# A change to a kernel

A Trainium2 kernel in Tile. Each change is traced through the code before it is run; then its result is given, and at the end why.

## The inputs

From the reference program:

~~~python
kernel_name = 'mk_seq_preln_d2_jaxref_r8_5ddeb3'
~~~

The reference program's inputs, by name, type and shape:

~~~text
L0_attn_hidden_states: float32 [2, 1024, 128]
L0_attn_q_w: float32 [128, 128]
L0_attn_k_w: float32 [128, 128]
L0_attn_v_w: float32 [128, 128]
L0_attn_b_w: float32 [128, 4]
L0_attn_qc_w: float32 [128, 1, 4]
L0_attn_kc_w: float32 [128, 1, 4]
L0_attn_vc_w: float32 [128, 1, 4]
L0_attn_fir_w1: float32 [128, 1, 1]
L0_attn_fir_w3: float32 [128, 1, 3]
L0_attn_fir_w7: float32 [128, 1, 7]
L0_attn_fir_w31: float32 [128, 1, 31]
L0_attn_mlp_w1: float32 [224, 128]
L0_attn_mlp_b1: float32 [128]
L0_attn_mlp_w2: float32 [128, 24]
L0_attn_mlp_b2: float32 [24]
L0_attn_gate_log_temp: float32 [4]
L0_attn_onorm_w: float32 [32]
L0_attn_o_w: float32 [128, 128]
L0_ffn_router_w: float32 [8, 128]
L0_ffn_router_b: float32 [8]
L0_ffn_gate_w: float32 [8, 512, 128]
L0_ffn_up_w: float32 [8, 512, 128]
L0_ffn_down_w: float32 [8, 128, 512]
L1_attn_Wq: float32 [128, 128]
L1_attn_bq: float32 [128]
L1_attn_Wk: float32 [128, 128]
L1_attn_bk: float32 [128]
L1_attn_Wv: float32 [128, 128]
L1_attn_bv: float32 [128]
L1_attn_Wo: float32 [128, 128]
L1_attn_bo: float32 [128]
L1_ffn_Wr: float32 [8, 128]
L1_ffn_W1: float32 [8, 128, 512]
L1_ffn_b1: float32 [8, 512]
L1_ffn_Wo: float32 [512, 128]
L1_ffn_bo: float32 [128]
L1_ffn_gamma: float32 [128]
L1_ffn_beta: float32 [128]
~~~

## The kernel

This version passes the check below. Parts that the changes do not touch are left out, as marked.

~~~python
import math
from contextlib import ExitStack
import numpy as np
import concourse.bass as bass
import concourse.tile as tile
from concourse import mybir
from concourse._compat import with_exitstack
from concourse.masks import make_identity
F32 = mybir.dt.float32
BF16 = mybir.dt.bfloat16
I32 = mybir.dt.int32
AF = mybir.ActivationFunctionType
ALU = mybir.AluOpType
AX = mybir.AxisListType
PSUM = bass.MemoryType.PSUM
DRAM = bass.MemoryType.DRAM
P = 128
B = 2
L = 1024
T = B * L
NT = T // P
NTB = L // P
C = 32
NC_ = L // C
H = 4
NE = 8
FF = 512
NT0 = 2 * NT + NE - 1 + 1
NT1 = NT + NE - 1
PADROW = 2 * T
WCOLS = {}
CCOLS = {}
def _cols(table, spec):
    o = 0
    for n, w in spec:
        table[n] = (o, o + w)
        o += w
    return o
NW = _cols(WCOLS, [
# ... lines 40 to 49 left out
NCST = _cols(CCOLS, [
# ... lines 51 to 54 left out
def mixer_moe_kernel(ctx, tc, x_d, w_d, w2_d, taps_d, cst_d, rope_d, toep_d, wf0_d, wf1_d, out_d, dbg=None):
    nc = tc.nc
    dbg = dbg or {}
    def dump(name, ap):
        if name in dbg:
            nc.sync.dma_start(out=dbg[name], in_=ap)
    uid = [0]
    def nm(s):
        uid[0] += 1
        return f"{s}_{uid[0]}"
    cp = ctx.enter_context(tc.tile_pool(name="cp", bufs=1))
    sm = ctx.enter_context(tc.tile_pool(name="sm", bufs=4))
    dr = ctx.enter_context(tc.tile_pool(name="dr", bufs=1, space=DRAM))
    xs = cp.tile([P, NT, P], F32, name="xs")
# ... lines 69 to 73 left out
    wt = cp.tile([P, NW], F32, name="wt")
    nc.scalar.dma_start(out=wt, in_=w_d)
    cst = cp.tile([P, NCST], F32, name="cst")
    nc.scalar.dma_start(out=cst, in_=cst_d)
    ident = cp.tile([P, P], F32, name="ident")
    make_identity(nc, ident)
    ones = cp.tile([P, P], F32, name="ones")
    nc.gpsimd.memset(ones, 1.0)
    def W(n):
        a, z = WCOLS[n]
        return (wt if n in W0 else wt2[0])[:, a:z]
    def K(n):
        a, z = CCOLS[n]
        return cst[:, a:z]
    def rsqrt(pool, v, shape, scale, eps, iters=3):
        a = pool.tile(shape, F32, tag="rsa", name=nm("rsa"))
        y = pool.tile(shape, F32, tag="rsy", name=nm("rsy"))
        t = pool.tile(shape, F32, tag="rst", name=nm("rst"))
        nc.vector.tensor_scalar(a, v, scale, eps, ALU.mult, ALU.add)
        nc.vector.tensor_scalar(y.bitcast(I32), a.bitcast(I32), -0.5, float(0x5F3759DF), ALU.mult, ALU.add)
        for _ in range(iters):
            nc.vector.scalar_tensor_tensor(t, a, -0.5, y, ALU.mult, ALU.mult)
            nc.vector.tensor_tensor(t, t, y, ALU.mult)
            nc.vector.scalar_tensor_tensor(y, t, 1.5, y, ALU.add, ALU.mult)
        return y
    def layernorm(src, dst, n, eps=1e-5):
        st = sm.tile([P, n, 6], F32, tag="bnst", name=nm("bnst"))
        mv = sm.tile([P, n, 2], F32, tag="bnmv", name=nm("bnmv"))
        for i in range(n):
            nc.vector.bn_stats(st[:, i, :], src[:, i, :])
        for i in range(n):
            nc.vector.bn_aggr(mv[:, i, :], st[:, i, :])
        r = rsqrt(sm, mv[:, :, 1], [P, n], 1.0, eps)
        for i in range(n):
            nc.vector.tensor_scalar(dst[:, i, :], src[:, i, :], mv[:, i, 0:1], r[:, i:i + 1],
                                    ALU.subtract, ALU.mult)
    def transpose4(pp, tag, src, i0, dst):
        ps = pp.tile([P, 512], F32, tag=tag, name=nm("tps"))
        for j in range(4):
            nc.tensor.transpose(ps[:, j * P:(j + 1) * P], src[:, i0 + j, :], ident)
        nc.scalar.copy(dst, ps)
    G = NTB * H
    with ExitStack() as l0:
        lp = l0.enter_context(tc.tile_pool(name="l0p", bufs=1))
        pp = l0.enter_context(tc.tile_pool(name="l0ps", bufs=3, space=PSUM))
        wk = l0.enter_context(tc.tile_pool(name="l0w", bufs=1))
        def big(tag, shape=None):
            return wk.tile(shape or [P, L], F32, tag=tag, name=nm(tag))
        def bank(name, tag="mm"):
            return pp.tile([P, 512], F32, tag=tag, name=nm(name))
        def tok(t):
            return t.rearrange("p (i c) -> p i c", c=P)
        def grp(t):
            return t.rearrange("p (g d) -> p g d", d=C)
        def bcg(a_, n=C):
            return a_.rearrange("p i h -> p (i h)").unsqueeze(2).to_broadcast([P, G, n])
        wtap = lp.tile([P, 3, 4, P], F32, name="wtap")
# ... lines 131 to 133 left out
        hT = [lp.tile([P, L + 4], F32, name=f"hT{b}") for b in range(B)]
        vo = lp.tile([P, 2, NT, P], F32, name="vo")
        fird = dr.tile([T, H, 4, C], F32, name="fird")
        rq = [lp.tile([P, 2, NTB, H], F32, name=f"rq{b}") for b in range(B)]
        beta = [lp.tile([P, NTB, H], F32, name=f"beta{b}") for b in range(B)]
        zero = lp.tile([P, P], F32, name="zero")
        nc.gpsimd.memset(zero, 0.0)
        NBD = 2
        bd = [wk.tile([P, 16, P], F32, bufs=1, name=f"bd{i}") for i in range(NBD)]
# ... lines 143 to 145 left out
        def block_diag(src):
            t = bd[bdi[0] % NBD]
            bdi[0] += 1
            for h in range(4):
                sl = slice(32 * h, 32 * h + 32)
                nc.scalar.copy(t[sl, :, sl], src[sl])
            return t
        fx = ExitStack()
        fp = fx.enter_context(tc.tile_pool(name="fir", bufs=1))
        v64 = fp.tile([P, 2, B, NC_, C], F32, name="v64")
        S = {0: {}, 1: {}}
        def stage_ln(b):
            h0 = big(f"tA{b}")
            layernorm(xs[:, b * NTB:(b + 1) * NTB, :], tok(h0), NTB)
            nc.gpsimd.memset(hT[b][:, 0:4], 0.0)
            for g in range(2):
                transpose4(pp, "mm", tok(h0), 4 * g, hT[b][:, 4 + 512 * g:4 + 512 * (g + 1)])
        def project(b, a_, tag):
            cm = big(tag)
            for g in range(2):
                ps = bank("pps")
                for j in range(4):
                    o = 512 * g + 1 + j
                    nc.tensor.matmul(ps, wtap[:, a_, j, :], hT[b][:, o:o + 512], start=(j == 0), stop=(j == 3))
                nc.scalar.activation(cm[:, 512 * g:512 * g + 512], ps, AF.Silu)
            return cm
        def stage_qk(b):
            s = S[b]
            ck = project(b, 1, f"tC{b}")
            sqs = [big(f"tE{b}"), big(f"afT{b}")]
            nc.scalar.activation(sqs[0], ck, AF.Square)
            kt = big(f"tD{b}")
            for g in range(2):
                transpose4(pp, "mm", tok(ck), 4 * g, kt[:, 512 * g:512 * g + 512])
            cq = project(b, 0, f"cq{b}")
            nc.scalar.activation(sqs[1], cq, AF.Square)
            ps = bank("pn")
            for j in range(4):
                for n, (w_, src, o) in enumerate(((K("hk"), sqs[0], 0), (W("bw"), hT[b], 4), (K("hq"), sqs[1], 0))):
                    nc.tensor.matmul(ps[32 * j:32 * j + 32, 0:256], w_, src[:, o + 256 * j:o + 256 * (j + 1)],
                                     start=(n == 0), stop=(n == 2), tile_position=(0, 32 * j))
            pnc = big(f"tA{b}")[:, 0:256]
            nc.scalar.copy(pnc, ps[:, 0:256])
            ps = bank("pnt")
            for i in range(2):
                nc.tensor.transpose(ps[:, P * i:P * (i + 1)], pnc[:, P * i:P * (i + 1)], ident)
            pn = ps[:, 0:256].rearrange("p (i j z) -> p j i z", i=2, z=32)
            tb = lp.tile([P, NTB, H], F32, tag="tb", bufs=1, name=nm("tb"))
            v4 = lambda t: t.rearrange("p (j i) h -> p j i h", i=2)
            nc.scalar.activation(v4(tb), pn[:, :, :, 8:12], AF.Tanh, scale=0.5)
            n2 = lp.tile([P, 2, NTB, H], F32, tag="n2", bufs=1, name=nm("n2"))
            for a_ in range(2):
                nc.vector.tensor_copy(v4(n2[:, a_]), pn[:, :, :, 4 * a_:4 * a_ + 4])
            r = rsqrt(sm, n2, [P, 2, NTB, H], 1.0, 1e-6)
            nc.vector.tensor_copy(rq[b], r)
            nc.vector.tensor_scalar(beta[b], tb, 0.5, 0.5, ALU.mult, ALU.add)
            brk = lp.tile([P, NTB, H], F32, name=nm("brk"))
            nc.vector.tensor_tensor(brk, rq[b][:, 1], beta[b], ALU.mult)
            s.update(q=cq, k=ck, kt=kt, brk=brk)
        def stage_a(b):
            s = S[b]
            ck, cq, kt, brk, rk2 = s["k"], s["q"], s["kt"], s["brk"], rq[b][:, 1]
            kn = s["kn"] = big(f"kn{b}")
            nc.vector.tensor_tensor(grp(kn), grp(kt), bcg(rk2), ALU.mult)
            at = big(f"tA{b}")
            kds = []
            for g in range(2):
                ps = bank("knt")
                for j in range(4):
                    nc.tensor.transpose(ps[:, j * P:(j + 1) * P], tok(kn)[:, 4 * g + j, :], ident)
                kds.append(block_diag(ps.rearrange("p (c t) -> p c t", t=C)))
            def inner(src, g):
                ps = bank("pa")
                for c in range(16):
                    c4 = c % 4
                    o = (16 * g + c) * C
                    nc.tensor.matmul(tok(ps)[32 * c4:32 * c4 + 32, c // 4, :], src[:, o:o + C], kds[g][:, c, :],
                                     start=True, stop=True, tile_position=(0, 32 * c4))
                return grp(ps)
            for g in range(2):
                gs = slice(16 * g, 16 * g + 16)
                nc.vector.tensor_tensor(grp(at)[:, gs, :], inner(ck, g), bcg(brk)[:, gs, :], ALU.mult)
                nc.gpsimd.tensor_tensor(grp(at)[:, gs, :], grp(at)[:, gs, :],
                                        K("mask")[:, :C].unsqueeze(1).to_broadcast([P, 16, C]), ALU.mult)
            kb = big(f"tE{b}")
            nc.gpsimd.tensor_tensor(grp(kb), grp(kt), bcg(brk), ALU.mult)
            af = big(f"tD{b}")
            for g in range(2):
                gs = slice(16 * g, 16 * g + 16)
                nc.vector.tensor_tensor(grp(af)[:, gs, :], inner(cq, g),
                                        K("mask")[:, C:].unsqueeze(1).to_broadcast([P, 16, C]), ALU.mult)
            s.update(at=at, af=af, kb=kb)
        def stage_v(b):
            cv = project(b, 2, f"tB{b}")
            vH = big(f"uT{b}")
            nc.vector.transpose(vH, cv)
            for h in range(H):
                h2, r = h // 2, h % 2
                hs = slice(32 * h, 32 * h + 32)
                nc.sync.dma_start(out=v64[64 * r + 32:64 * r + 64, h2, b].rearrange("p c d -> p (c d)"), in_=vH[hs])
                nc.sync.dma_start(out=v64[64 * r:64 * r + 32, h2, b, 1:].rearrange("p c d -> p (c d)"),
                                  in_=vH[hs, :L - C])
            for r in range(2):
                nc.gpsimd.memset(v64[64 * r:64 * r + 32, :, b, 0, :], 0.0)
            vt = vo[:, 1, b * NTB:(b + 1) * NTB, :]
            for g in range(2):
                transpose4(pp, "mm", tok(cv), 4 * g, vt[:, 4 * g:4 * g + 4, :].rearrange("p i c -> p (i c)"))
            vb = S[b]["vb"] = big(f"tB{b}")
            nc.gpsimd.tensor_tensor(grp(vb), vt.rearrange("p i (h d) -> p (i h) d", d=C), bcg(beta[b]), ALU.mult)
        def stage_inv(b):
            s = S[b]
            tm = big(f"tC{b}", [P, C, C])
            nc.vector.transpose(tm.rearrange("p i j -> p j i"), grp(s["at"]).rearrange("p g j -> p j g"))
            nc.vector.memset(tm.rearrange("p i j -> p (i j)")[:, 0::C + 1], 1.0)
            tp = big(f"tA{b}")
            for k in range(1, C - 1):
                n = C - 1 - k
                tv = tp[:, :n * k].rearrange("p (i j) -> p i j", j=k)
                nc.vector.tensor_tensor(tv, tm[:, k + 1:, k:k + 1].to_broadcast([P, n, k]),
                                        tm[:, k:k + 1, 0:k].to_broadcast([P, n, k]), ALU.mult)
                nc.vector.tensor_tensor(tm[:, k + 1:, 0:k], tm[:, k + 1:, 0:k], tv, ALU.add)
            tt = s["tt"] = big(f"tA{b}")
            nc.vector.transpose(grp(tt).rearrange("p g i -> p i g"), tm)
            s["afT"] = big(f"afT{b}")
            nc.vector.transpose(s["afT"], s["af"])
        def stage_uw(b):
            s = S[b]
            uT, wT = s["uT"], s["wT"] = big(f"uT{b}"), big(f"wT{b}")
            for g in range(2):
                tb = block_diag(grp(s["tt"])[:, 16 * g:16 * g + 16, :])
                hs = slice(512 * g, 512 * g + 512)
                for src in ("vb", "kb"):
                    ps = bank("pu", "uo")
                    for i in range(4):
                        for h in range(H):
                            o = (4 * g + i) * P + 32 * h
                            nc.tensor.matmul(tok(ps)[32 * h:32 * h + 32, i, :], s[src][:, o:o + C], tb[:, 4 * i + h, :],
                                             start=True, stop=True, tile_position=(0, 32 * h))
                    if src == "vb":
                        nc.scalar.copy(uT[:, hs], ps)
                    else:
                        nc.scalar.activation(wT[:, hs], ps, AF.Copy, scale=-1.0)
            s["uh"] = uT
        fos = []
        def fir(n):
            h2, q = n // 8, n % 8
            if q == 0:
                fos.append(fp.tile([P, C, 4, C], F32, tag="fo", name=nm("fo")))
            fo = fos[h2]
            if q % 2 == 0:
                tz_[0] = fp.tile([P, 8, P], F32, tag="tz", bufs=2, name=nm("tz"))
                nc.sync.dma_start(out=tz_[0], in_=toep_d[:, h2, 4 * q:4 * q + 8, :])
            ps = bank("fps")
            for dd in range(4):
                for r in range(2):
                    rs = slice(64 * r, 64 * r + 64)
                    nc.tensor.matmul(ps[rs, P * dd:P * dd + P],
                                     v64[rs, h2, :, :, 4 * q + dd].rearrange("p b c -> p (b c)"),
                                     tz_[0][rs, 4 * (q % 2) + dd, :], start=True, stop=True,
                                     tile_position=(64 * r, 64 * r))
            nc.scalar.copy(fo[:, :, :, 4 * q:4 * q + 4].rearrange("p t f d -> p d f t"),
                           ps.rearrange("p (d f t) -> p d f t", d=4, f=4))
            if q == 7:
                for r in range(2):
                    nc.sync.dma_start(
                        out=fird.rearrange("(c t) h f d -> h c t (f d)", t=C)[2 * h2 + r],
                        in_=fo[64 * r:64 * r + 64].rearrange("p t f d -> p t (f d)"))
        tz_ = [None]
        spsum = {b: pp.tile([P, P], F32, tag=f"sps{b}", bufs=1, name=f"sps{b}") for b in range(B)}
        sbd = {b: [lp.tile([P, P], F32, name=f"S{b}_{i}") for i in range(8)] for b in range(B)}
        for b in range(B):
            nc.gpsimd.memset(sbd[b][0], 0.0)
            nc.tensor.matmul(spsum[b], zero, zero, start=True, stop=True)
        def scan(b, c):
            s = S[b]
            g, c4 = c // 4, c % 4
            rs = slice(32 * c4, 32 * c4 + 32)
            cs = slice(c * C, c * C + C)
            if c4 == 0:
                s["ups"] = bank("ups", "uo")[:, 0:P]
                nc.tensor.matmul(s["ups"], s["uT"][:, g * P:(g + 1) * P], ident, start=True, stop=True)
            ups = s["ups"]
            if c > 0:
                nc.tensor.matmul(ups[rs, :], s["wT"][:, cs], sbd[b][c % 8], start=False, stop=True,
                                 skip_group_check=True, tile_position=(0, 32 * c4))
            nc.scalar.copy(s["uh"][rs, g * P:(g + 1) * P], ups[rs, :])
            if c < NC_ - 1:
                for h in range(H):
                    o = g * P + 32 * h
                    nc.tensor.matmul(spsum[b][32 * h:32 * h + 32, 32 * h:32 * h + 32], s["kn"][rs, o:o + C],
                                     s["uh"][rs, o:o + C], start=False, stop=True, skip_group_check=True,
                                     tile_position=(32 * c4, 32 * h))
                nc.scalar.copy(sbd[b][(c + 1) % 8], spsum[b])
        def outputs(b, g):
            s = S[b]
            ops = bank("ops")[:, 0:P]
            for c4 in range(4):
                c = 4 * g + c4
                nc.tensor.matmul(ops[32 * c4:32 * c4 + 32, :], s["q"][:, c * C:c * C + C], sbd[b][c % 8],
                                 start=True, stop=True, tile_position=(0, 32 * c4))
            for h in range(H):
                for c4 in range(4):
                    rs = slice(32 * c4, 32 * c4 + 32)
                    o = g * P + 32 * h
                    nc.tensor.matmul(ops[rs, 32 * h:32 * h + 32], s["afT"][rs, o:o + C], s["uh"][rs, o:o + C],
                                     start=False, stop=True, skip_group_check=True, tile_position=(32 * c4, 32 * c4))
            nc.scalar.copy(vo[:, 0, b * NTB + g, :], ops)
        LAG = 12
        stage_ln(0), stage_ln(1)
        stage_qk(0), stage_v(0), stage_a(0)
        stage_qk(1), stage_inv(0), stage_v(1), stage_a(1), stage_uw(0)
        def scan_step(b, c):
            if c < NC_:
                scan(b, c)
            if c % 4 == 0 and 0 < c <= NC_:
                outputs(b, c // 4 - 1)
        for c in range(LAG):
            scan_step(0, c)
            if c < 8:
                fir(2 * c), fir(2 * c + 1)
        stage_inv(1), stage_uw(1)
        for c in range(LAG, NC_ + LAG + 1):
            scan_step(0, c)
            scan_step(1, c - LAG)
        fx.close()
        tmpi = lp.tile([P, H], F32, name="tmpi")
        t0 = sm.tile([P, H], F32, tag="s1", name="t0")
        t1 = sm.tile([P, H], F32, tag="s1", name="t1")
        nc.vector.tensor_scalar(t0, W("glt"), -1.0, None, ALU.mult)
        nc.vector.tensor_tensor(t0, t0, W("glt"), ALU.min)
        nc.scalar.activation(t0, t0, AF.Exp)
        nc.scalar.activation(t0, t0, AF.Ln, bias=1.0)
        nc.vector.tensor_scalar(t1, W("glt"), 0.0, 0.5, ALU.max, ALU.add)
        nc.vector.tensor_tensor(t1, t1, t0, ALU.add)
        nc.vector.reciprocal(tmpi, t1)
        ows = lp.tile([P, P], F32, name="ows")
        nc.vector.tensor_scalar(ows, W("ow"), W("onw"), None, ALU.mult)
        lt = l0.enter_context(tc.tile_pool(name="l0z", bufs=1))
        fr, sm_, ab_, sd_ = {}, {}, {}, {}
        def branch(b, i):
            if i < 4:
                return fr[b].rearrange("p i h f d -> p f (i h) d")[:, i]
            return vo[:, i - 4, b * NTB:(b + 1) * NTB, :].rearrange("p i (h d) -> p (i h) d", d=C)
        def stats(b, i):
            z = branch(b, i)
            nc.vector.tensor_reduce(sm_[b][:, i, :], z, AX.X, ALU.add)
            mean = sm.tile([P, G], F32, tag="mean", name=nm("mean"))
            nc.vector.tensor_scalar(mean, sm_[b][:, i, :], 1.0 / C, None, ALU.mult)
            dv, sq = big(f"tC{b}" if i % 2 else f"tD{b}"), big(f"tE{b}")
            nc.gpsimd.tensor_tensor(grp(dv), z, mean.unsqueeze(2).to_broadcast([P, G, C]), ALU.subtract)
            nc.vector.tensor_reduce(ab_[b][:, i, :], z, AX.X, ALU.add, apply_absolute_value=True)
            nc.scalar.activation(sq, dv, AF.Square)
            nc.vector.tensor_reduce(sd_[b][:, i, :], grp(sq), AX.X, ALU.add)
        for b in range(B):
            fr[b] = lt.tile([P, NTB, H, 4, C], F32, tag="fr", bufs=2, name=nm("fr"))
            nc.sync.dma_start(out=fr[b].rearrange("p i h f d -> p i (h f d)"),
                              in_=fird[b * L:(b + 1) * L].rearrange("(i p) h f d -> p i (h f d)", p=P))
            sm_[b] = lp.tile([P, 6, G], F32, name=f"sum{b}")
            ab_[b] = lp.tile([P, 6, G], F32, name=f"abs{b}")
            sd_[b] = lp.tile([P, 6, G], F32, name=f"ssd{b}")
            for i in (5, 0, 1, 2, 3):
                stats(b, i)
        for b in range(B):
            z = branch(b, 4)
            nc.gpsimd.tensor_tensor(z, z, bcg(rq[b][:, 0]), ALU.mult)
            stats(b, 4)
            stt = big(f"tA{b}")[:, :NTB * 96].rearrange("p (i h s) -> p i h s", h=H, s=24)
            sv = stt.rearrange("p i h (r s) -> p r (i h) s", s=4)
            t2 = sm.tile([P, 6, G], F32, tag="t2", bufs=2, name=nm("t2"))
            nc.vector.tensor_scalar(sv[:, :, :, 0], sm_[b], 1.0 / C, None, ALU.mult)
            nc.vector.tensor_scalar(sv[:, :, :, 2], ab_[b], 1.0 / C, None, ALU.mult)
            nc.vector.tensor_tensor(t2, sm_[b], sv[:, :, :, 0], ALU.mult)
            nc.vector.tensor_tensor(t2, t2, sd_[b], ALU.add)
            nc.scalar.activation(sv[:, :, :, 1], sd_[b], AF.Sqrt, scale=1.0 / (C - 1))
            nc.scalar.activation(sv[:, :, :, 3], t2, AF.Sqrt)
            dump(f"stt{b}", stt)
            lg = sm.tile([P, NTB, H, 6], F32, tag="lg", bufs=2, name=nm("lg"))
            for g in range(2):
                ps = bank("sps")
                for j in range(4):
                    nc.tensor.transpose(ps[:96, j * P:(j + 1) * P],
                                        stt[:, 4 * g + j].rearrange("p h s -> p (h s)"), ident)
                sT = lt.tile([P, 512], F32, tag="sT", name=nm("sT"))
                nc.scalar.copy(sT[:96], ps[:96])
                hid = lt.tile([P, 512], F32, tag="hid", name=nm("hid"))
                ps = bank("hps")
                nc.tensor.matmul(ps, W("w1h"), hT[b][:, 4 + 512 * g:4 + 512 * g + 512], start=True, stop=False)
                nc.tensor.matmul(ps, W("w1s")[:96], sT[:96], start=False, stop=True)
                nc.scalar.activation(hid, ps, AF.Gelu, bias=W("b1"))
                ps = bank("lps")[:, :96].rearrange("p (i s) -> p i s", s=24)
                for j in range(4):
                    nc.tensor.matmul(ps[:, j], hid[:, j * P:(j + 1) * P], W("w2"), start=True, stop=True)
                nc.vector.tensor_tensor(lg[:, 4 * g:4 * g + 4].rearrange("p i h s -> p i (h s)"), ps,
                                        W("b2").unsqueeze(1).to_broadcast([P, 4, 24]), ALU.add)
            l6 = lg.rearrange("p i h s -> p (i h) s")
            mx = sm.tile([P, NTB, H], F32, tag="mx", name=nm("mx"))
            fmx = mx.rearrange("p i h -> p (i h)")
            nc.vector.tensor_reduce(fmx, l6, AX.X, ALU.max)
            nc.vector.tensor_tensor(l6, l6, bcg(mx, 6), ALU.subtract)
            nc.vector.tensor_tensor(lg, lg, tmpi.unsqueeze(1).unsqueeze(3).to_broadcast([P, NTB, H, 6]), ALU.mult)
            nc.scalar.activation(lg, lg, AF.Exp)
            nc.vector.tensor_reduce(fmx, l6, AX.X, ALU.add)
            nc.vector.reciprocal(mx, mx)
            nc.vector.tensor_tensor(l6, l6, bcg(mx, 6), ALU.mult)
            fu = big(f"tB{b}")
            for i in range(6):
                wb_ = l6[:, :, i:i + 1].to_broadcast([P, G, C])
                z = branch(b, i)
                if i == 0:
                    nc.vector.tensor_tensor(grp(fu), z, wb_, ALU.mult)
                else:
                    t = big(f"tC{b}" if i % 2 else f"tD{b}")
                    eng = nc.gpsimd if i % 2 else nc.vector
                    eng.tensor_tensor(grp(t), z, wb_, ALU.mult)
                    nc.vector.tensor_tensor(fu, fu, t, ALU.add)
            sq = big(f"tE{b}")
            nc.scalar.activation(sq, fu, AF.Square)
            ms = sm.tile([P, G], F32, tag="ms", name=nm("ms"))
            nc.vector.tensor_reduce(ms, grp(sq), AX.X, ALU.add)
            r = rsqrt(sm, ms, [P, G], 1.0 / C, 1e-5)
            nc.vector.tensor_tensor(grp(fu), grp(fu), r.unsqueeze(2).to_broadcast([P, G, C]), ALU.mult)
            for g in range(2):
                fT = lt.tile([P, 512], F32, tag="fT", name=nm("fT"))
                transpose4(pp, "mm", tok(fu), 4 * g, fT)
                ps = bank("ops")
                for j in range(4):
                    nc.tensor.matmul(ps[:, P * j:P * (j + 1)], fT[:, P * j:P * (j + 1)], ows, start=True, stop=True)
                xv = xs[:, b * NTB + 4 * g:b * NTB + 4 * g + 4, :]
                nc.vector.tensor_tensor(xv, xv, tok(ps), ALU.add)
        dump("br", vo)
    dump("x1", xs)
    cp2 = ctx.enter_context(tc.tile_pool(name="cp2", bufs=1))
    wt2[0] = cp2.tile([P, NW2], F32, name="wt2")
    nc.sync.dma_start(out=wt2[0], in_=w2_d)
    def route(rp, pp, lg, nk, nt):
        io8 = K("iota8")
        ohs, ms_ = [], []
        cur = lg
        for k in range(nk):
            m = rp.tile([P, NT], F32, name=nm("rm"))
            nc.vector.tensor_reduce(m, cur, AX.X, ALU.max)
            eq = rp.tile([P, NT, NE], F32, name=nm("req"))
            nc.vector.tensor_tensor(eq, cur, m.unsqueeze(2).to_broadcast([P, NT, NE]), ALU.is_ge)
            nc.vector.tensor_tensor(eq, eq, io8.unsqueeze(1).to_broadcast([P, NT, NE]), ALU.mult)
            e = rp.tile([P, NT], F32, name=nm("re"))
            nc.vector.tensor_reduce(e, eq, AX.X, ALU.min)
            oh = rp.tile([P, NT, NE], F32, name=nm("roh"))
            nc.vector.tensor_tensor(oh, io8.unsqueeze(1).to_broadcast([P, NT, NE]),
                                    e.unsqueeze(2).to_broadcast([P, NT, NE]), ALU.is_equal)
            if k + 1 < nk:
                nxt = rp.tile([P, NT, NE], F32, name=nm("rnx"))
                nc.vector.scalar_tensor_tensor(nxt, oh, -3.0e38, cur, ALU.mult, ALU.add)
                cur = nxt
            ohs.append(oh)
            ms_.append(m)
        gates = None
        if nk == 2:
            d = rp.tile([P, NT], F32, name=nm("rd"))
            nc.vector.tensor_tensor(d, ms_[1], ms_[0], ALU.subtract)
            nc.scalar.activation(d, d, AF.Exp)
            gates = rp.tile([P, 2, NT], F32, name=nm("rg"))
            nc.vector.tensor_scalar(gates[:, 0, :], d, 1.0, None, ALU.add)
            nc.vector.reciprocal(gates[:, 0, :], gates[:, 0, :])
            nc.vector.tensor_tensor(gates[:, 1, :], d, gates[:, 0, :], ALU.mult)
            O = rp.tile([P, NT, NE], F32, name=nm("rO"))
            nc.vector.tensor_tensor(O, ohs[0], ohs[1], ALU.add)
        else:
            O = ohs[0]
        O2 = O.rearrange("p i e -> p (i e)")
        ps = pp.tile([P, 512], F32, tag="mm", name=nm("rps"))
        nc.tensor.matmul(ps[:, 0:P], O2, ones, start=True, stop=True)
        tot = rp.tile([P, P], F32, name=nm("rtot"))
        nc.vector.tensor_copy(tot, ps[:, 0:P])
        ps2 = pp.tile([P, 512], F32, tag="mm", name=nm("rps2"))
        nc.tensor.matmul(ps2[:, 0:P], K("triu"), O2, start=True, stop=False)
        nc.tensor.matmul(ps2[:, 0:P], tot, K("L0"), start=False, stop=True)
        nc.tensor.matmul(ps2[:, P:P + NE], tot, K("E8"), start=True, stop=True)
        rk_ = rp.tile([P, NT, NE], F32, name=nm("rrk"))
        nc.vector.tensor_copy(rk_.rearrange("p i e -> p (i e)"), ps2[:, 0:P])
        cnt = rp.tile([P, NE], F32, name=nm("rcnt"))
        nc.vector.tensor_copy(cnt, ps2[:, P:P + NE])
        t3 = rp.tile([P, NE, 16], F32, name=nm("rt3"))
        nc.vector.tensor_tensor(t3, cnt.unsqueeze(2).to_broadcast([P, NE, 16]),
                                K("c128").unsqueeze(1).to_broadcast([P, NE, 16]), ALU.is_gt)
        ntile = rp.tile([P, NE], F32, name=nm("rnt"))
        nc.vector.tensor_reduce(ntile, t3, AX.X, ALU.add)
        t4 = rp.tile([P, NE, NE], F32, name=nm("rt4"))
        nc.vector.tensor_tensor(t4, ntile.unsqueeze(1).to_broadcast([P, NE, NE]),
                                K("tri8").rearrange("p (a c) -> p a c", a=NE), ALU.mult)
        st = rp.tile([P, NE], F32, name=nm("rst_"))
        nc.vector.tensor_reduce(st, t4, AX.X, ALU.add)
        en = rp.tile([P, NE], F32, name=nm("ren"))
        nc.vector.tensor_tensor(en, st, ntile, ALU.add)
        t5 = rp.tile([P, nt, NE], F32, name=nm("rt5"))
        nc.vector.tensor_tensor(t5, en.unsqueeze(1).to_broadcast([P, nt, NE]),
                                K("iotaNT")[:, :nt].unsqueeze(2).to_broadcast([P, nt, NE]), ALU.is_le)
        ei = rp.tile([P, nt], F32, name=nm("rei"))
# ... lines 543 to 545 left out
        eidx = rp.tile([P, nt], I32, name=nm("reidx"))
        nc.vector.tensor_copy(eidx, ei)
        nki = nk * NT
        rk = rp.tile([P, nk, NT], F32, name=nm("rrk2"))
        ft = rp.tile([P, nk, NT], F32, name=nm("rft"))
        for k in range(nk):
            t6 = rp.tile([P, NT, NE], F32, name=nm("rt6"))
            nc.vector.tensor_tensor(t6, ohs[k], rk_, ALU.mult)
            nc.vector.tensor_reduce(rk[:, k, :], t6, AX.X, ALU.add)
            t7 = rp.tile([P, NT, NE], F32, name=nm("rt7"))
# ... lines 556 to 559 left out
        t8 = rp.tile([P, nki, 15], F32, name=nm("rt8"))
        nc.vector.tensor_tensor(t8, rkf.unsqueeze(2).to_broadcast([P, nki, 15]),
                                K("m128").unsqueeze(1).to_broadcast([P, nki, 15]), ALU.is_ge)
        tq = rp.tile([P, nki], F32, name=nm("rtq"))
        nc.vector.tensor_reduce(tq, t8, AX.X, ALU.add)
        row = rp.tile([P, nki], F32, name=nm("rrow"))
        nc.vector.scalar_tensor_tensor(row, tq, -float(P), rkf, ALU.mult, ALU.add)
        tl = rp.tile([P, nki], F32, name=nm("rtl"))
        nc.vector.tensor_tensor(tl, ftf, tq, ALU.add)
        rowb = rp.tile([P, nki], BF16, name=nm("rrowb"))
        nc.vector.tensor_copy(rowb, row)
        tlb = rp.tile([P, nki], BF16, name=nm("rtlb"))
        nc.vector.tensor_copy(tlb, tl)
        OB = rp.tile([P, nki, P], BF16, name=nm("rOB"))
        nc.vector.tensor_tensor(OB, rowb.unsqueeze(2).to_broadcast([P, nki, P]),
                                io128b.unsqueeze(1).to_broadcast([P, nki, P]), ALU.is_equal)
        AA = rp.tile([P, nki, 2, nt], BF16, name=nm("rAA"))
        oa = rp.tile([P, nki, nt], BF16, name=nm("roa"))
# ... lines 578 to 581 left out
        ps3 = pp.tile([P, 512], F32, tag="mm", name=nm("rps3"))
# ... lines 583 to 585 left out
        v1 = rp.tile([P, nt], F32, name=nm("rv1"))
        nc.vector.tensor_copy(v1, ps3[:, 0:nt])
        pad = rp.tile([P, nt], F32, name=nm("rpad"))
        nc.vector.tensor_scalar(pad, v1, 0.5, None, ALU.is_lt)
        raw = rp.tile([P, nt], F32, name=nm("rraw"))
        nc.vector.tensor_scalar(raw, v1, float(P), -float(P), ALU.mult, ALU.add)
        nc.vector.tensor_tensor(raw, raw, ps3[:, nt:2 * nt], ALU.add)
        tok = rp.tile([P, nt], F32, name=nm("rtok"))
# ... lines 594 to 599 left out
        toki = rp.tile([P, nt], I32, name=nm("rtoki"))
        nc.vector.tensor_copy(toki, tok)
        pb = rp.tile([P, 1], F32, name=nm("rpb"))
        nc.vector.tensor_scalar(pb, K("pidx"), float(nk * T + P), None, ALU.add)
        nc.vector.scalar_tensor_tensor(raw, pad, pb, raw, ALU.mult, ALU.add)
        dsti = rp.tile([P, nt], I32, name=nm("rdsti"))
        nc.vector.tensor_copy(dsti, raw)
        return toki, dsti, eidx, gates
    io128b = cp.tile([P, P], BF16, name="io128b")
    nc.vector.tensor_copy(io128b, K("iota128"))
    iontb = cp.tile([P, NT0], BF16, name="iontb")
    nc.vector.tensor_copy(iontb, K("iotaNT"))
    ipb = cp.tile([P, 32], BF16, name="ipb")
    nc.vector.tensor_copy(ipb, K("ip"))
    def router_logits(pp, hs, rw, lg, i0, n, bias):
        hTr = cp2.tile([P, 512], F32, name=nm("hTr"), tag="hTr", bufs=2)
        for g in range(n // 4):
            if g > 0:
                hTr = cp2.tile([P, 512], F32, name=nm("hTr"), tag="hTr", bufs=2)
            transpose4(pp, "mm", hs, 4 * g, hTr)
            ps = pp.tile([P, 512], F32, tag="mm", name=nm("rl"))
            for j in range(4):
                nc.tensor.matmul(ps[:, j * NE:(j + 1) * NE], hTr[:, j * P:(j + 1) * P], rw, start=True, stop=True)
            dst = lg[:, i0 + 4 * g:i0 + 4 * g + 4, :]
            src = ps[:, :4 * NE].rearrange("p (i e) -> p i e", e=NE)
# ... lines 625 to 628 left out
    with ExitStack() as f0:
        rp = f0.enter_context(tc.tile_pool(name="f0r", bufs=1))
        fw = f0.enter_context(tc.tile_pool(name="f0w", bufs=3))
        pp = f0.enter_context(tc.tile_pool(name="f0ps", bufs=2, space=PSUM))
        h1d = dr.tile([T, P], F32, name="h1d")
        yd = dr.tile([2 * T + P, P], F32, name="yd")
        lg0 = rp.tile([P, NT, NE], F32, name="lg0")
        for b in range(B):
            h1 = fw.tile([P, NTB, P], F32, tag="h1", bufs=2, name=nm("h1"))
# ... lines 638 to 643 left out
        for j in range(NT0):
            wg = fw.tile([P, 3 * FF], F32, tag="wg", name=nm("wg0"))
            e = nc.sync.value_load(eidx[0:1, j:j + 1], min_val=0, max_val=(NE - 1) * P)
            nc.sync.dma_start(out=wg, in_=wf0_d[bass.ds(e, P), :])
            xg = fw.tile([P, P], F32, tag="xg", name=nm("xg"))
            nc.gpsimd.indirect_dma_start(out=xg, out_offset=None, in_=h1d,
                                         in_offset=bass.IndirectOffsetOnAxis(ap=toki[:, j:j + 1], axis=0))
            px = pp.tile([P, P], F32, tag="mm", name=nm("px"))
            nc.tensor.transpose(px, xg, ident)
            xT = fw.tile([P, P], F32, tag="xT", name=nm("xT"))
            nc.vector.tensor_copy(xT, px)
            pg = pp.tile([P, 4, P], F32, tag="pg", name=nm("pg"))
            pu = pp.tile([P, 4, P], F32, tag="pu", name=nm("pu"))
            for c in range(4):
                nc.tensor.matmul(pg[:, c, :], wg[:, c * P:(c + 1) * P], xT, start=True, stop=True)
            for c in range(4):
                nc.tensor.matmul(pu[:, c, :], wg[:, FF + c * P:FF + (c + 1) * P], xT, start=True, stop=True)
            sg = fw.tile([P, 4, P], F32, tag="sg", name=nm("sg"))
            nc.scalar.activation(sg, pg, AF.Silu)
            nc.vector.tensor_tensor(sg, sg, pu, ALU.mult)
            py = pp.tile([P, P], F32, tag="py", name=nm("py"))
# ... lines 665 to 667 left out
            ys = fw.tile([P, P], F32, tag="ys", bufs=4, name=nm("ys"))
# ... lines 669 to 671 left out
        for i in range(0, NT, 4):
            yl = fw.tile([P, 2, 4, P], F32, tag="yl", name=nm("yl"))
# ... lines 674 to 681 left out
    NH = 16
    SC = 1.0 / math.sqrt(8.0)
    with ExitStack() as a1:
        ap_ = a1.enter_context(tc.tile_pool(name="a1p", bufs=1))
        aw = a1.enter_context(tc.tile_pool(name="a1w", bufs=2))
        pp = a1.enter_context(tc.tile_pool(name="a1ps", bufs=2, space=PSUM))
        rope = ap_.tile([P, 2, L], F32, name="rope")
        nc.sync.dma_start(out=rope, in_=rope_d)
        qsts = [ap_.tile([P, 4, L], BF16, name=f"qst{i}") for i in range(3)]
        ksts = [ap_.tile([P, 2, L], BF16, name=f"kst{i}") for i in range(3)]
# ... lines 692 to 694 left out
        for b in range(B):
            xb = xs[:, b * NTB:(b + 1) * NTB, :]
            h2 = aw.tile([P, NTB, P], F32, tag="h2", bufs=1, name=nm("h2"))
            layernorm(xb, h2, NTB)
            nc.gpsimd.tensor_tensor(xb, xb, W("bo").unsqueeze(1).to_broadcast([P, NTB, P]), ALU.add)
            hT2 = aw.tile([P, L], F32, tag="hT2", bufs=1, name=nm("hT2"))
            for g in range(2):
                transpose4(pp, "mm", h2, 4 * g, hT2[:, 512 * g:512 * (g + 1)])
            va = aw.tile([P, NTB, 9 * NH + 24], F32, tag="va", name=nm("va"))
            nc.gpsimd.memset(va, 1.0)
            for g in range(2):
                ps = pp.tile([P, 4, P], F32, tag="mm", name=nm("vps"))
                for j in range(4):
                    nc.tensor.matmul(ps[:, j, :], hT2[:, 512 * g + P * j:512 * g + P * (j + 1)], W("Wv"),
                                     start=True, stop=True)
                for j in range(4):
                    nc.vector.tensor_tensor(
# ... lines 712 to 715 left out
            for n in ("q", "k"):
                qr = aw.tile([P, L], F32, tag="qr", bufs=1, name=nm("qr"))
                for g in range(2):
                    gs = slice(512 * g, 512 * g + 512)
                    pa = pp.tile([P, 512], F32, tag="mm", name=nm("pa"))
                    nc.tensor.matmul(pa, W("W" + n), hT2[:, gs], start=True, stop=True)
                    nc.vector.scalar_tensor_tensor(qr[:, gs], pa, W("b" + n), rope[:, 0, gs], ALU.add, ALU.mult)
                    pb = pp.tile([P, 512], F32, tag="mm", name=nm("pb"))
                    nc.tensor.matmul(pb, W("W" + n + "s"), hT2[:, gs], start=True, stop=True)
                    tq = aw.tile([P, 512], F32, tag="tq", bufs=1, name=nm("tq"))
                    nc.vector.scalar_tensor_tensor(tq, pb, W("b" + n + "s"), rope[:, 1, gs], ALU.add, ALU.mult)
                    nc.vector.tensor_tensor(qr[:, gs], qr[:, gs], tq, ALU.add)
                sq = aw.tile([P, L], F32, tag="t4", bufs=1, name=nm("sq"))
                nc.scalar.activation(sq, qr, AF.Square)
                n2 = aw.tile([NH, L], F32, tag="n2" + n, bufs=1, name=nm("n2"))
                for g in range(2):
                    gs = slice(512 * g, 512 * g + 512)
                    ps = pp.tile([P, 512], F32, tag="mm", name=nm("nps"))
                    nc.tensor.matmul(ps[:NH, :], K("hsum"), sq[:, gs], start=True, stop=True)
                    nc.vector.tensor_copy(n2[:, gs], ps[:NH, :])
                nrm[n] = n2
                sp = aw.tile([P, 3, L], BF16, tag="sp", bufs=1, name=nm("sp"))
                r1 = aw.tile([P, L], F32, tag="t4", bufs=1, name=nm("r1"))
                nc.scalar.copy(sp[:, 0, :], qr)
                nc.vector.tensor_tensor(r1, qr, sp[:, 0, :], ALU.subtract)
                nc.scalar.copy(sp[:, 1, :], r1)
                nc.vector.tensor_tensor(sp[:, 2, :], r1, sp[:, 1, :], ALU.subtract)
                sd = dr.tile([NH, 64, L], BF16, name=nm("sd"))
# ... lines 744 to 746 left out
            km = sm.tile([NH, 1], F32, tag="km", name=nm("km"))
            nc.vector.tensor_reduce(km, nrm["k"], AX.X, ALU.max)
            sh = aw.tile([NH, L], F32, tag="sh", bufs=1, name=nm("sh"))
            nc.scalar.activation(sh, nrm["q"], AF.Sqrt, scale=km)
            ssp = aw.tile([NH, 3, L], BF16, tag="ssp", bufs=1, name=nm("ssp"))
            sr = aw.tile([NH, L], F32, tag="sr", bufs=1, name=nm("sr"))
# ... lines 753 to 757 left out
            cT = aw.tile([P, NC_, C], F32, tag="cT", name=nm("cT"))
            def scores(g, qh, kt):
                if qh == 0 and kt == 0:
                    i = (4 * b + g) % 3
                    for hp in range(2):
# ... lines 763 to 765 left out
                qst, kst = qsts[(4 * b + g) % 3], ksts[(4 * b + g) % 3]
                qs = slice(512 * qh, 512 * qh + 512)
                pt = []
                for pr in range(2):
                    sc = pp.tile([P, 2, 512], F32, tag="sc", bufs=3, name=nm("sc"))
                    for hp in range(2):
                        nc.tensor.matmul(sc[:, hp, :], kst[:, pr, kt * P:(kt + 1) * P], qst[:, 2 * pr + hp, qs],
                                         start=True, stop=True)
                    pe = aw.tile([P, 2, 512], F32, tag="pe", bufs=5, name=nm("pe"))
                    nc.scalar.activation(pe, sc, AF.Exp, scale=SC)
# ... lines 776 to 779 left out
            for n_, (g, qh, kt) in enumerate(seq):
# ... lines 781 to 783 left out
                if kt == 0:
                    acc = pp.tile([P, 512], F32, tag="mm", name=nm("acc"))
                for j in range(4):
                    nc.tensor.matmul(acc[32 * j:32 * j + 32, :],
                                     va[:, kt, 9 * (4 * g + j):9 * (4 * g + j) + C],
                                     pt[j // 2][:, j % 2, :], start=(kt == 0), stop=(kt == NTB - 1),
                                     tile_position=(0, 32 * j))
                if kt == NTB - 1:
                    ct = aw.tile([P, 16, C], F32, tag="ct", name=nm("ct"))
                    nc.vector.transpose(ct.rearrange("p c d -> p (c d)"), acc)
                    rc = sm.tile([P, 16], F32, tag="rc", name=nm("rc"))
# ... lines 795 to 797 left out
            cC = aw.tile([P, L], F32, tag="cC", name=nm("cC"))
            nc.vector.transpose(cC, cT.rearrange("p c d -> p (c d)"))
            for g in range(2):
                ps = pp.tile([P, 4, P], F32, tag="mm", name=nm("wps"))
                for j in range(4):
                    nc.tensor.matmul(ps[:, j, :], cC[:, 512 * g + P * j:512 * g + P * (j + 1)], W("Wo"),
                                     start=True, stop=True)
                xv = xs[:, b * NTB + 4 * g:b * NTB + 4 * g + 4, :]
                nc.vector.tensor_tensor(xv, xv, ps, ALU.add)
    dump("x3", xs)
    with ExitStack() as f1:
        rp = f1.enter_context(tc.tile_pool(name="f1r", bufs=1))
        fw = f1.enter_context(tc.tile_pool(name="f1w", bufs=3))
        pp = f1.enter_context(tc.tile_pool(name="f1ps", bufs=2, space=PSUM))
        h3d = dr.tile([T, 2 * P], F32, name="h3d")
        lg1 = rp.tile([P, NT, NE], F32, name="lg1")
        for b in range(B):
            xb = xs[:, b * NTB:(b + 1) * NTB, :]
            h3 = fw.tile([P, NTB, P], F32, tag="h3", bufs=2, name=nm("h3"))
# ... lines 817 to 823 left out
        for j in range(NT1):
            w1 = fw.tile([P, FF + 4], F32, tag="w1", name=nm("w1"))
            e = nc.sync.value_load(eidx[0:1, j:j + 1], min_val=0, max_val=(NE - 1) * P)
            nc.sync.dma_start(out=w1, in_=wf1_d[bass.ds(e, P), :])
            xg = fw.tile([P, 2 * P], F32, tag="xg1", name=nm("xg1"))
            nc.gpsimd.indirect_dma_start(out=xg, out_offset=None, in_=h3d,
                                         in_offset=bass.IndirectOffsetOnAxis(ap=toki[:, j:j + 1], axis=0))
            px = pp.tile([P, P], F32, tag="px", name=nm("px1"))
            nc.tensor.transpose(px, xg[:, 0:P], ident)
            xT = fw.tile([P, P], F32, tag="xT1", name=nm("xT1"))
            nc.vector.tensor_copy(xT, px)
            pg = pp.tile([P, 4, P], F32, tag="pg", name=nm("pg1"))
            ge = fw.tile([P, 4, P], F32, tag="ge", name=nm("ge"))
            for c in range(4):
                nc.tensor.matmul(pg[:, c, :], w1[:, c * P:(c + 1) * P], xT, start=True, stop=True)
            for c in range(4):
                nc.scalar.activation(ge[:, c, :], pg[:, c, :], AF.Gelu, bias=w1[:, FF + c:FF + c + 1])
            py = pp.tile([P, P], F32, tag="py", name=nm("py1"))
            for c in range(4):
                nc.tensor.matmul(py, ge[:, c, :], W("Wo1")[:, c * P:(c + 1) * P], start=(c == 0), stop=(c == 3))
            y = fw.tile([P, 1, P], F32, tag="y1", name=nm("y1"))
# ... lines 845 to 849 left out
            nc.gpsimd.indirect_dma_start(out=out_d, out_offset=bass.IndirectOffsetOnAxis(ap=dsti[:, j:j + 1], axis=0),
                                         in_=y[:, 0, :], in_offset=None, bounds_check=T - 1, oob_is_err=False)
def host_arrays(i):
    f = np.float32
# ... lines 854 to 856 left out
    def put(n, v):
        s, e = WCOLS[n]
        (w if n in W0 else w2)[:, s:e] = v
# ... lines 860 to 870 left out
    put("onw", np.tile(g("onorm_w"), 4)[:, None])
# ... lines 872 to 890 left out
    def cput(n, v):
        s, e = CCOLS[n]
        cst[:, s:e] = v
# ... lines 894 to 918 left out
    rope = np.stack([np.tile(cos.T, (16, 1)), np.tile((sin * sgn).T, (16, 1))], axis=1).astype(f)
# ... lines 920 to 935 left out
def kernel(**inputs):
    import concourse.bacc as bacc
    from concourse.bass_utils import run_bass_kernel_spmd
    nc = bacc.Bacc("TRN2", target_bir_lowering=False, num_devices=1)
    arrays, args = {}, []
    for name, v in host_arrays(inputs).items():
        arrays[f"in_{name}_dram"] = v
        args.append(nc.dram_tensor(f"in_{name}_dram", v.shape, mybir.dt.from_np(v.dtype),
                                   kind="ExternalInput").ap())
    args.append(nc.dram_tensor("out_0_dram", (T, P), F32, kind="ExternalOutput").ap())
# ... lines 946 to 950 left out
~~~

## The check

Each version is built for the chip and then run in the instruction-level simulator with its race detector on. The run must end, and the outputs must be finite and agree with the reference within bounds. A version can fail by a data race, a semaphore race, a deadlock, NaN or inf, wrong values, a read of memory that it has not written, or a refusal by the build. The simulator fills memory that was never written with NaN and refuses most reads of bytes that still belong to an earlier tile. Tile gives a tile its slot at its first write; tiles of one tag take their slots in the order in which the code first writes them, while other ready work may be reordered; a deadlock over slots is found when the kernel is built.

## Change 1, to the kernel above

~~~diff
--- before.py
+++ after.py
@@ -326,8 +326,10 @@
                 nc.tensor.matmul(s["ups"], s["uT"][:, g * P:(g + 1) * P], ident, start=True, stop=True)
             ups = s["ups"]
             if c > 0:
-                nc.tensor.matmul(ups[rs, :], s["wT"][:, cs], sbd[b][c % 8], start=False, stop=True,
-                                 skip_group_check=True, tile_position=(0, 32 * c4))
+                for h in range(H):
+                    hs = slice(32 * h, 32 * h + 32)
+                    nc.tensor.matmul(ups[rs, hs], s["wT"][hs, cs], sbd[b][c % 8][hs, hs], start=False, stop=True,
+                                     skip_group_check=True, tile_position=(32 * h, 32 * c4))
             nc.scalar.copy(s["uh"][rs, g * P:(g + 1) * P], ups[rs, :])
             if c < NC_ - 1:
                 for h in range(H):
@@ -336,35 +338,37 @@
                                      s["uh"][rs, o:o + C], start=False, stop=True, skip_group_check=True,
                                      tile_position=(32 * c4, 32 * h))
                 nc.scalar.copy(sbd[b][(c + 1) % 8], spsum[b])
-        def outputs(b, g):
+        def outputs(b, g, z):
             s = S[b]
-            ops = bank("ops")[:, 0:P]
-            for c4 in range(4):
-                c = 4 * g + c4
-                nc.tensor.matmul(ops[32 * c4:32 * c4 + 32, :], s["q"][:, c * C:c * C + C], sbd[b][c % 8],
-                                 start=True, stop=True, tile_position=(0, 32 * c4))
-            for h in range(H):
+            if z == 0:
+                s["ops"] = bank("ops")[:, 0:P]
+                for c4 in range(4):
+                    c = 4 * g + c4
+                    nc.tensor.matmul(s["ops"][32 * c4:32 * c4 + 32, :], s["q"][:, c * C:c * C + C], sbd[b][c % 8],
+                                     start=True, stop=True, tile_position=(0, 32 * c4))
+            for h in ((), (0, 1), (2,), (3,))[z]:
                 for c4 in range(4):
                     rs = slice(32 * c4, 32 * c4 + 32)
                     o = g * P + 32 * h
-                    nc.tensor.matmul(ops[rs, 32 * h:32 * h + 32], s["afT"][rs, o:o + C], s["uh"][rs, o:o + C],
+                    nc.tensor.matmul(s["ops"][rs, 32 * h:32 * h + 32], s["afT"][rs, o:o + C], s["uh"][rs, o:o + C],
                                      start=False, stop=True, skip_group_check=True, tile_position=(32 * c4, 32 * c4))
-            nc.scalar.copy(vo[:, 0, b * NTB + g, :], ops)
-        LAG = 12
+            if z == 3:
+                nc.scalar.copy(vo[:, 0, b * NTB + g, :], s["ops"])
+        LAG = 8
         stage_ln(0), stage_ln(1)
         stage_qk(0), stage_v(0), stage_a(0)
         stage_qk(1), stage_inv(0), stage_v(1), stage_a(1), stage_uw(0)
         def scan_step(b, c):
             if c < NC_:
                 scan(b, c)
-            if c % 4 == 0 and 0 < c <= NC_:
-                outputs(b, c // 4 - 1)
+            if 4 <= c < NC_ + 4:
+                outputs(b, c // 4 - 1, c % 4)
         for c in range(LAG):
             scan_step(0, c)
             if c < 8:
                 fir(2 * c), fir(2 * c + 1)
         stage_inv(1), stage_uw(1)
-        for c in range(LAG, NC_ + LAG + 1):
+        for c in range(LAG, NC_ + LAG + 4):
             scan_step(0, c)
             scan_step(1, c - LAG)
         fx.close()
~~~

### Trace

1. The diff in order.
   - `scan`: one K=128 matmul into `ups[rs, :]` (tag "uo") becomes four K=32, N=32 matmuls into `ups[rs, hs]`, at `tile_position=(32 * h, 32 * c4)`.
   - `outputs(b, g, z)`: the PSUM tile moves to `s["ops"]` (tag "mm") and the work is spread over four calls.
   - `LAG`: 12 becomes 8.
   - `scan_step`: `outputs` is called for every c in 4..35.
   - The last loop's bound becomes `NC_ + LAG + 4`.

2. Operands of the new `scan` matmul. `s["wT"][hs, cs]` is 32 partitions from 32h by 32 columns. `sbd[b][c % 8][hs, hs]` is 32 by 32 from partition 32h. The output starts at partition 32*c4. The Trainium skill (TensorE: Matmul & The Clock Gate) says the row of the tile position must match the operands' start partition and the column the output's. For h=2, c4=1 that is (64, 32), with operands at 64 and output at 32. The shapes and positions are legal.

3. Does dropping the off-diagonal blocks change the sum? `nc.tensor.matmul(spsum[b], zero, zero, start=True, stop=True)` zeroes all of `spsum`, and the updates write only `spsum[b][32 * h:32 * h + 32, 32 * h:32 * h + 32]`. `sbd[b][0]` is memset to 0.0 and later slots are whole copies of `spsum`. Rows hs of `sbd` are therefore zero outside columns hs, so four block products equal the old full product.

4. Accumulation bits. At c4 = 0, `nc.tensor.matmul(s["ups"], ..., ident, start=True, stop=True)` writes 128 partitions by 128 columns and sets the bits. Each new matmul has `start=False` and hits its own 32 columns, so it adds once per element. If the writes land, the values are right.

5. Do the four writes conflict with one another? Take b=0, c=1: c4=1, rs=32:64.
   - h=0: tile (0, 32), output partitions 32..63, columns 0..31.
   - h=1: tile (32, 32), same partitions, columns 32..63.
   - h=2: tile (64, 32), columns 64..95.
   - h=3: tile (96, 32), columns 96..127.
   All four go to one bank, since `ups` is a slice of one `[P, 512]` F32 tile of 2 KiB per partition, and to one quadrant. Their row tiles are four different ones of the 32-row mode.

6. What orders them? They are adjacent on TensorE, and none reads what another wrote. The TensorE page states that matmuls on different row groups run concurrently, starting about 4 ns apart, while completions stay in program order. Completion order does not keep their writes apart in time. The PSUM page says different row tiles may not access one bank at once and that software must synchronise them. It reports measured collisions for two row tiles of one tiling mode in one bank × quadrant: error 1004 at four or more fp32 columns, and here there are 32. Tile gives two TensorE instructions on one bank queue order only, which is said to suffice except across row tiles. No semaphore stands between h and h+1, so the hazard is open.

7. Is the same shape present elsewhere in the kernel, which would cast doubt on step 6? In `outputs` the tile is `(32 * c4, 32 * c4)`: row tile c4 always meets quadrant c4, so different row tiles write different quadrants. `fir` uses `(64 * r, 64 * r)`, again separate quadrants. The `spsum` update uses `(32 * c4, 32 * h)`: within one step the row tile is fixed and the quadrants differ. Between steps c and c+1 the row tile changes on the same quadrants, but the ScalarE copy of `spsum` lies between. The other column-tiled sites have row 0 with K=128. Only the new loop puts several row tiles into one quadrant back to back. It does so on every step with c > 0: c=1 as above, c=17 the same at c4=1, and c=31 with tiles (0,96), (32,96), (64,96), (96,96) into partitions 96..127.

8. `outputs` indices. c=4 gives g=0, z=0; c=7 gives g=0, z=3; c=18 gives g=3, z=2; c=35 gives g=7, z=3. The tuple `((), (0, 1), (2,), (3,))[z]` covers each h once. Batch 1 reaches c - LAG = 43 - 8 = 35 in the last trip, so its group 7 is copied. Batch 0 at c of 36 and above does nothing.

9. Is the `sbd` ring overwritten before z=0 reads it? At c=8, `scan(0, 8)` writes slot 9 % 8 = 1, then z=0 for g=1 reads slots 4..7. At c=32 no scan runs, and slots 28..31 % 8 = 4..7 are read. Nothing collides. `uh` for group g is complete once c=4g+3 is done, before z=1 at c=4g+5.

10. Can holding `ops` for four steps starve tag "mm", which has three slots? During c=4..7 batch 0 holds one and the FIR tiles cycle. Their releases come from their own copies. Even if a FIR tile had to take the held slot, z=1..3 need no new "mm" slot, so they can proceed. From c=12 two `ops` tiles are open, one per batch, with no FIR left, because FIR ends at c=7. The next z=0 follows its batch's z=3 in the code. No cycle appears.

11. LAG = 8 and the "uo" tag. At the break c=7 has copied the last rows of group 1, so batch 0's `ups` is free when `stage_uw(1)` asks for banks. Batch 1 scans only after `stage_uw(1)` has filled its `uT` and `wT`. The bank count stays 3 + 3 + 1 + 1 = 8.

12. Weighing. Shapes, values, rings and slots hold. The fault met first is at `scan(0, 1)`: concurrent row tiles writing one bank × quadrant with nothing between them, repeated at every later step. The forecast is a PSUM bank conflict between TensorE writes; the remaining doubt is whether the simulator models row-tile conflicts.

Verdict before the run: it fails with a data race (chance of passing: 24 in 100).

### Result

The version failed with a data race.

~~~text
PsumBankConflict: PSUM bank conflict (core 0): PE WRITE(ups_101_831) and the earlier PE WRITE(ups_101_831) both use PSUM bank 7, partitions 32-63, and nothing orders them: the earlier instruction is PE instruction #359 and engine PE is only synchronized with PE instructions through #354. PSUM collision: two Tensor Engine matmuls from different row tiles (stationary operands at SBUF partitions 0 and 32, tiling mode 32x32) write the same PSUM bank quadrant (partitions 32-63 and 32-63) without ordering. The PE array runs different row tiles of one tiling mode concurrently; on trn2 this is NRT error 1004 (PSUM_COLLISION) at 4 or more fp32 columns per matmul and silently wrong sums at 1-2 columns.
Prior Instruction I-862 :  PE Matmult wait:S[Activation_49]>=65 out=[dt.float32@ups_101_831_set+16384:[[512, 32], [1, 32]]] in=[dt.float32@S0_1_112_set:[[128, 32], [1, 32]], dt.float32@wT0_96_750_set+32:[[1024, 32], [1, 32]]] start_tensor_calc=False stop_tensor_calc=True tile_size=(32, 32) tile_position=(0, 32) 
Current Instruction I-863 :  PE Matmult out=[dt.float32@ups_101_831_set+16416:[[512, 32], [1, 32]]] in=[dt.float32@S0_1_112_set+4128:[[128, 32], [1, 32]], dt.float32@wT0_96_750_set+32800:[[1024, 32], [1, 32]]] start_tensor_calc=False stop_tensor_calc=True tile_size=(32, 32) tile_position=(32, 32) 
~~~

## Trying a fix

Step 6 found it: I-862 and I-863 are h=0 and h=1 at scan(0, 1), row tiles 0 and 32 writing bank 7, partitions 32-63. With eight banks taken, a K=128 matmul in row tile 0 removes the conflict without another bank.

~~~diff
--- before.py
+++ after.py
@@ -327,8 +327,6 @@
             ups = s["ups"]
             if c > 0:
-                for h in range(H):
-                    hs = slice(32 * h, 32 * h + 32)
-                    nc.tensor.matmul(ups[rs, hs], s["wT"][hs, cs], sbd[b][c % 8][hs, hs], start=False, stop=True,
-                                     skip_group_check=True, tile_position=(32 * h, 32 * c4))
+                nc.tensor.matmul(ups[rs, :], s["wT"][:, cs], sbd[b][c % 8], start=False, stop=True,
+                                 skip_group_check=True, tile_position=(0, 32 * c4))
             nc.scalar.copy(s["uh"][rs, g * P:(g + 1) * P], ups[rs, :])
             if c < NC_ - 1:
~~~

One matmul per step now spans all 128 rows and writes its quadrant once, so no two row tiles meet in `ups`. The split `outputs` and `LAG = 8` stay: in `ops`, row tile c4 still meets only quadrant c4, and ring slots 4..7 or 0..3 are read before their next write. The remaining risk is `ops` held over four steps among three "mm" slots; z=1..3 request no slot, so a deadlock is unlikely. Chance of passing: 93 in 100.

The patched version passed the check.

The run confirms that the loop's fault is gone and that the split `outputs` and `LAG = 8` pass together, though neither was run alone; the patched version was not run on a chip. The patch cures the fault and gives up the per-head K=32 blocks in `scan`. "row tile c4 still meets only quadrant c4" holds for z=1..3; z=0 uses K=128 at `tile_position=(0, 32 * c4)`. No other place needs mending.

## Why change 1 failed

The rule stands in the PSUM page of the Trainium skill: different row tiles of one tiling mode must not write one bank × quadrant unsynchronised. Disjoint columns do not help. Before the change, one K=128 instruction made each step's update, so no pair existed. The sum is the same either way, because `sbd` is zero outside its diagonal blocks. On trn2, at 32 columns, the page reports error 1004 (this kernel not run on a chip).

The trace in hindsight. The forecast was right, and step 6 decided it, with the tiles that step 5 had listed.

Steps 5 and 6 hold. The bank count 3 + 3 + 1 + 1 = 8 recounts as written.

The result settles step 12's doubt: the simulator does model row-tile conflicts. The patched version keeps the split `outputs` and `LAG = 8`, so its pass agrees with steps 8 to 11.

To carry over. Matmuls in different row tiles of one tiling mode must not write the same PSUM bank and 32-partition quadrant with only the PE queue order between them; disjoint columns do not separate them either. Check this wherever a matmul is split into smaller row tiles. Put the outputs of different row tiles into different banks or quadrants, or order the writes by a wait.
